# A change to a kernel

A Trainium2 kernel in raw Bass. Each change is traced through the code before it is run; then its result is given, and at the end why.

## The inputs

The reference program's inputs, by name, type and shape:

~~~text
x: float32 [6250, 64]
src: int32 [200000]
dst: int32 [200000]
edge_attr_16: float32 [200000, 16]
edge_attr_32: float32 [200000, 32]
L0_gnn_msg_w1: float32 [3, 144, 64]
L0_gnn_msg_b1: float32 [3, 64]
L0_gnn_msg_w2: float32 [3, 64, 64]
L0_gnn_msg_b2: float32 [3, 64]
L0_gnn_upd_w: float32 [3, 128, 64]
L0_gnn_upd_b: float32 [3, 64]
L1_gnn_W_f: float32 [160, 64]
L1_gnn_b_f: float32 [64]
L1_gnn_W_s: float32 [160, 64]
L1_gnn_b_s: float32 [64]
L1_gnn_gamma: float32 [64]
L1_gnn_beta: float32 [64]
L3_gnn_u: float32 [256, 64]
L3_gnn_W1: float32 [96, 128]
L3_gnn_b1: float32 [128]
L3_gnn_W2: float32 [192, 64]
L3_gnn_b2: float32 [64]
~~~

## The kernel

This version passes the check below. Parts that the changes do not touch are left out, as marked.

~~~python
from contextlib import ExitStack, contextmanager
import concourse.bass as bass
from concourse import mybir
F32 = mybir.dt.float32
I32 = mybir.dt.int32
BF16 = mybir.dt.bfloat16
FP16 = mybir.dt.float16
ALU = mybir.AluOpType
ACT = mybir.ActivationFunctionType
AX = mybir.AxisListType.X
P = 128
N = 6250
E = 200000
D = 64
E16, E32 = 16, 32
# ... lines 16 to 18 left out
NW = -(-N // P)
NPAD = NW * P
LASTW = N - (NW - 1) * P
GT = 4
GE = GT * P
RUNS = (E + (GT - 1) * NW * NW) // GT
NG = -(-(RUNS + NW * (P - 1)) // P)
NG += -NG % 8
NS = NG * GE
NRUN = NG * P
CF = E // P
TAIL = E - P * CF
OC = 8
NOCT = -(-(CF + 1) // OC)
C = NOCT * OC
LAST = CF - (NOCT - 1) * OC
assert 0 <= LAST < OC and TAIL > 0 and NOCT % 2 == 0
WB = 52
PADKEY = 60 * P
assert NW <= WB < PADKEY // P
RW = 56
SRC_F, DST_F, SRC_I, DST_I, HERE, THERE = range(6)
A16, A32 = 6, 6 + E16
# ... lines 42 to 45 left out
FILL = 114
assert (NS // P) % FILL == 0
def build(nc, x, src, dst, ea16, ea32, w1, b1, w2, b2, wu, bu, wf, bf, ws, bs, gamma, beta, v1, c1, v2, c2, out):
    ctx = ExitStack()
    def sb(name, shape, dt=F32):
        return ctx.enter_context(nc.sbuf_tensor(name, shape, dt))
    stage_sems = [[]]
    def sem(name):
        stage_sems[-1].append(nc.alloc_semaphore(name))
        return stage_sems[-1][-1]
    @contextmanager
    def new_stage():
        stage_sems.append([])
        yield
        nc.clear_and_free_semaphores(stage_sems.pop())
        nc.all_engine_barrier()
    def dram(name, shape, dt=F32):
        return nc.dram_tensor(name, shape, dt, kind="Internal").ap()
    with ctx:
        by_src = dram("by_src", [NS, RW])
# ... lines 66 to 71 stand in the diff
        iota_f = sb("iota_f", [P, P])
        iota_b = sb("iota_b", [P, P], BF16)
        ident = sb("ident", [P, P])
        ident_b = sb("ident_b", [P, P], BF16)
# ... lines 76 to 80 left out
        window_of = sb("window_of", [1, 2, 4 * P], I32)
        window_base = sb("window_base", [P, 2, 4 * P])
# ... lines 83 to 104 left out
        banks = [ctx.enter_context(nc.psum_tensor(f"bank{i}", [P, 512], F32)) for i in range(7)]
        bank_bf = ctx.enter_context(nc.psum_tensor("bank_bf", [P, 1024], BF16))
# ... lines 107 to 109 left out
        def then(dve, ins):
            vector_count[0] += 1
            ins.then_inc(vector_step, 1)
            dve.wait_ge(vector_step, vector_count[0])
        def rolling(eng, steps, width, last_lag, tick):
            lead = -(-(width + last_lag) // width)
            whole = steps // width
            def at(i, k):
                def part(lag):
                    s = i * width + (k - lag)
                    if isinstance(i, int) and not 0 <= s < steps:
                        return None
                    return (k - lag) % width, s, i * width + (k - lag + 1), i + ((k - lag) // width + 1)
# ... lines 123 to 130 left out
        def at_least(eng, s, value, scale=1):
            if isinstance(value, int) and value <= 0:
                return
            eng.wait_ge(s, value * scale)
        def by_slot(eng, steps, width, f):
            for h in range(width):
                f(h, 0)
            with eng.Fori(1, steps // width) as i:
                for h in range(width):
                    f(h, i)
            for h in range(steps % width):
                f(h, steps // width)
        order = ExitStack()
        def ob(name, shape, dt=F32):
            return order.enter_context(nc.sbuf_tensor(name, shape, dt))
# ... lines 146 to 150 left out
        hots = [ob(f"hots{k}", [P, 2 * OC, WB], BF16) for k in range(2)]
# ... lines 152 to 164 left out
        before = ob("before", [P, 4, NW])
# ... lines 166 to 171 left out
        fill = ob("fill", [P, FILL, RW])
# ... lines 173 to 187 left out
        filled, filled_dst = sem("filled"), sem("filled_dst")
# ... lines 189 to 196 left out
        with ExitStack() as stack:
# ... lines 198 to 228 left out
            def _(sp):
# ... lines 230 to 234 left out
                def spread(v):
# ... lines 236 to 271 left out
                for o in range(2):
# ... lines 273 to 278 left out
                    sp.dma_start(window_of[:, o, :], window_row[o]).then_inc(windows_out[o], 16)
                    sp.dma_start(window_base[:, o, :], base_row[o].broadcast_to([P, 4 * P])).then_inc(windows_out[o], 16)
                    sp.wait_ge(windows_out[o], 64)
            @block.scalar
# ... lines 283 to 292 stand in the diff
                then(dve, dve.memset(keys_i[0][:, CF:C], PADKEY))
                dve.memset(keys_i[1][:, CF:C], PADKEY).then_inc(keys_in, 1)
                dve.memset(place[:], 0.0)
                then(dve, dve.memset(tables[0][:], 0.0))
# ... lines 297 to 418 left out
        def sort_edges():
            rec = [ob(f"sort_rec{h}", [P, OC, RW]) for h in range(2)]
            st16 = [ob(f"st16_{h}", [P, OC, E16]) for h in range(2)]
            st32 = [ob(f"st32_{h}", [P, OC, E32]) for h in range(2)]
            slots = [ob(f"slots{h}", [P, OC], I32) for h in range(2)]
# ... lines 424 to 427 left out
            here = ob("here", [P, 4, 2])
# ... lines 429 to 444 left out
            def compared(t):
                bank, at, width = blocks[t]
                return same[bank][:, at:at + width]
            with nc.Block() as block:
                @block.sync
                def _(sp):
                    def load(h, i):
                        at_least(sp, copied[h], 4 * i)
                        cols = bass.ds((2 * i + h) * OC, OC)
                        sp.dma_start(st16[h][:], e16_c[:, cols, :]).then_inc(staged[h], 16)
                        sp.dma_start(st32[h][:], e32_c[:, cols, :]).then_inc(staged[h], 16)
# ... lines 456 to 459 left out
                    sp.dma_start(st32[h][0:TAIL, LAST, :], ea32[P * CF:, :]).then_inc(tail_in, 16)
                    sp.wait_ge(tail_in, 32)
                    cols = slice((steps - 1) * OC, (steps - 1) * OC + LAST)
                    sp.dma_start(st16[h][:, 0:LAST, :], e16_c[:, cols, :]).then_inc(staged[h], 16)
# ... lines 464 to 469 stand in the diff
                        act.activation(r[:, :, THERE], ones[:, 0:OC], ACT.Copy, scale=0.0).then_inc(s["constant"], 1)
                    act.wait_ge(s["constant"], 2)
                    def tick(part):
                        if p := part(0):
# ... lines 474 to 476 left out
                            act.activation(hots_t[h][:], bank_bf[0:2 * WB, :], ACT.Copy).then_inc(s["turned_sb"], 1)
                        if p := part(0):
# ... lines 479 to 481 left out
                            cols = bass.ds(st * OC, OC)
                            act.activation(rec[h][:, :, A16:A16 + E16], st16[h][:], ACT.Copy).then_inc(copied[h], 1)
                            act.activation(rec[h][:, :, A32:A32 + E32], st32[h][:], ACT.Copy).then_inc(copied[h], 1)
                            act.activation(rec[h][:, :, SRC_F:DST_F + 1], both_f[:, cols, :], ACT.Copy).then_inc(copied[h], 1)
# ... lines 486 to 524 left out
                def _(dve):
# ... lines 526 to 573 left out
                    def tick(part):
                        if p := part(0):
                            h, st, n, nth = p
                            at_least(dve, s["hots_turned"], n - 2)
                            at_least(dve, s["picked"], 2 * (n - 2))
                            window_hots(dve, hots[h], st * OC).then_inc(s["hots_ready"], 1)
                        if p := part(1):
                            h, st, n, nth = p
                            for u in range(2):
                                grow(n, u)
                                rank_low(h, n, u)
                                pick(h, n, u)
                                settle(h, n, nth, u)
                    rolling(dve, steps, 2, 1, tick)
                @block.tensor
                def _(pe):
                    def tick(part):
# ... lines 591 to 598 left out
                        if p := part(0):
                            h, st, n, nth = p
                            pe.wait_ge(s["turned_sb"], n)
                            for u in range(2):
# ... lines 603 to 610 left out
                                cols = hots_t[h][:, 4 * u * P:4 * (u + 1) * P]
                                for t in range(4):
                                    to, width = compared(t), (t + 1) * P
                                    pe.matmul(to, lhsT=cols[:, t * P:width], rhs=cols[:, 0:width], start=True, stop=False,
                                              skip_group_check=True)
# ... lines 616 to 620 left out
                                for c in range(4):
                                    for q in range(2):
                                        last = pe.matmul(looked[u][:, c * 2 * NW:(c + 1) * 2 * NW],
                                                         lhsT=cols[0:WB, c * P:(c + 1) * P],
                                                         rhs=tables[u][:, q, :, :].rearrange("p o w -> p (o w)"),
# ... lines 626 to 631 stand in the diff
            steps = NG // MG
            rec = [ob(f"move_rec{h}", [P, MG, GT * RW]) for h in range(W)]
            ids_i = ob("run_ids_i", [P, MG], I32)
            spare = ob("spare", [P, MG])
# ... lines 636 to 642 stand in the diff
            runs_out = by_dst.rearrange("(r j) f -> r (j f)", j=GT)
            with nc.Block() as block:
                @block.sync
# ... lines 646 to 654 stand in the diff
                    def write(h, i):
                        n = i * W + h + 1
                        pool.wait_ge(s["noted"], n)
                        pool.wait_ge(s["aimed"], n)
                        pool.sem_inc(turn, 1)
                        for g in range(MG):
                            pool.indirect_dma_start(
                                out=runs_out, out_offset=bass.IndirectOffsetOnAxis(ap=target[h][:, g:g + 1], axis=0),
                                in_=rec[h][:, g, :], in_offset=None).then_inc(moved[h], 16)
                    pool.wait_ge(filled_dst, 16 * (NS // P // FILL))
                    by_slot(pool, steps, W, write)
                    for h in range(W):
                        pool.wait_ge(moved[h], 16 * MG * len(range(h, steps, W)))
                @block.vector
                def _(dve):
                    dve.wait_ge(s["ids"], 1)
                    then(dve, dve.tensor_copy(spare[:], ids_i[:]))
                    def aim(h, i):
                        n = i * W + h + 1
                        dve.wait_ge(rec_in[h], 16 * (i + 1))
                        at_least(dve, s["aimed"], n - 1)
                        at_least(dve, s["next"], n - 1)
                        dve.scalar_tensor_tensor(out=past[:], in0=rec[h][:, :, SRC_F], scalar=0.0, in1=spare[:],
                                                 op0=ALU.is_lt, op1=ALU.mult).then_inc(s["past"], 1)
                        dve.tensor_copy(here[:], rec[h][:, :, HERE].bitcast(I32)).then_inc(s["here"], 1)
                        dve.tensor_scalar(rec[h][:, :, THERE].bitcast(I32), spare[:], float(-NRUN), None,
                                          ALU.add).then_inc(s["noted"], 1)
                        dve.wait_ge(s["past"], n)
                        dve.wait_ge(s["here"], n)
# ... lines 684 to 689 stand in the diff
            sort_edges()
        with new_stage():
            move_runs()
        order.close()
        far_rows = sb("far_rows", [P, WC, 2 * D])
        NEARB = sb("NEARB", [P, NW, 3, 2 * D], BF16)
        ACC2 = sb("ACC2", [P, NW, E32 + 1])
        NEAR = sb("NEAR", [P, NW, 2 * D])
        ACC = sb("ACC", [P, NW, D])
        H = sb("H", [P, NW, D])
# ... lines 700 to 702 left out
        S = NEAR[:, :, 0:D]
# ... lines 704 to 729 left out
        def split(dve, rows, width):
            for q in range(3):
                then(dve, dve.tensor_copy(NEARB[:, :, q, 0:width], rows))
                if q < 2:
                    then(dve, dve.tensor_tensor(rows, rows, NEARB[:, :, q, 0:width], ALU.subtract))
# ... lines 735 to 737 left out
                def _(dve):
                    steps(dve)
                @block.scalar
                def _(act):
                    take_roots(act)
        def linear(name, weight, width, k_rows, near, near_width, far=None):
            staged, turned = sem(name + "_staged"), sem(name + "_turned")
            turned_in, product, taken = sem(name + "_turned_in"), sem(name + "_product"), sem(name + "_taken")
            far_ready, far_out = sem(name + "_far_ready"), sem(name + "_far_out")
# ... lines 747 to 751 left out
            with nc.Block() as block:
                @block.vector
                def _(dve):
                    def put(i, n, first):
                        if not first:
                            dve.wait_ge(turned, i)
                        dve.tensor_copy(stage[:, :, 0:D], H[:, bass.ds(i * WC, WC), :]).then_inc(staged, 1)
                        if both == 2:
                            dve.tensor_copy(stage[:, :, D:], ACC[:, bass.ds(i * WC, WC), :]).then_inc(staged, 1)
                    put(0, 1, True)
                    with dve.Fori(1, NWC) as i:
                        put(i, i + 1, False)
# ... lines 764 to 781 left out
                def _(act):
                    def go(i, n, first):
# ... lines 784 to 790 left out
                        for q, (a, b) in enumerate(parts):
                            rows = banks[2 + q][:, 0:(b - a) * width].rearrange("p (j f) -> p j f", f=width)
# ... lines 793 to 801 left out
                if far is not None:
                    @block.sync
                    def _(sp):
                        rows = far.rearrange("(w p) f -> p w f", p=P)
                        with sp.Fori(0, NWC) as i:
                            sp.wait_ge(far_ready, (i + 1) * len(parts))
                            sp.dma_start(rows[:, bass.ds(i * WC, WC), :],
                                         far_rows[:, :, 0:far_width]).then_inc(far_out, 16)
                        sp.wait_ge(far_out, 16 * NWC)
        act_mark = sb("act_mark", [P, 1])
        bn = sb("bn", [P, 3, D])
        edge = ExitStack()
        WG = 4
        W2 = 8
        def eb(name, shape, dt=F32, slots=1):
            return [edge.enter_context(nc.sbuf_tensor(f"{name}{h}", shape, dt)) for h in range(slots)]
        rec = eb("rec", [P, 2, GT, RW], F32, WG)
        far_in = eb("far_in", [P, 2 * GT, D], F32, WG)
        onehot = eb("onehot", [P, 2 * GT, P], BF16, WG)
        onehot_t = eb("onehot_t", [P, 2 * GT, P], BF16)
        key_in = eb("key_in", [P, 2 * GT, 4], BF16)
        e_flat = eb("e_flat", [P, P])
        e_t = eb("e_t", [P, P], F32, 2)
        z, = eb("z", [P, 2 * GT, D])
        zz, = eb("zz", [P, 2 * GT, D])
        zr, = eb("zr", [P, 2 * GT, D])
        zr_t, = eb("zr_t", [P, GT, P])
        biased, = eb("biased", [P, 2 * GT, D])
        v, = eb("v", [P, 2 * GT, D])
# ... lines 831 to 853 stand in the diff
                "key_ready", "onehot_ready", "e_ready", "turned", "turned_sb", "h_ps", "z_ready", "square1", "sum1",
                "var1", "root1", "relu_ready", "relu_turned", "relu_t", "v_ps", "bias_ready", "epsvar", "v_ready",
                "square2", "sum2", "var2", "root2", "rec2", "m_ready", "piece0", "rest", "piece1", "piece2", "acc_ps",
                "acc_first", "acc_added")}
            rec_in = [sem(f"rec_in{h}_l{l}") for h in range(WG)]
            far_ready = [sem(f"far_ready{h}_l{l}") for h in range(WG)]
            BE, BH, BR, BV, BA = banks[1], banks[2], banks[3], banks[4], banks[5]
            BO = bank_bf
            with nc.Block() as block:
                @block.sync
                def _(sp):
                    def load(h, i):
                        st = i * WG + h
                        at_least(sp, s["onehot_ready"], st - WG + 1)
                        at_least(sp, s["e_ready"], st - WG + 1)
                        at_least(sp, s["z_ready"], st - WG + 1)
                        sp.dma_start(rec[h][:].rearrange("p g j f -> p g (j f)"),
                                     slot_rows[0][:, bass.ds(2 * st, 2), :]).then_inc(rec_in[h], 16)
                    by_slot(sp, steps, WG, load)
                @block.gpsimd
                def _(pool):
                    def gather(h, i):
                        pool.wait_ge(rec_in[h], 16 * (i + 1))
                        at_least(pool, s["z_ready"], i * WG + h - WG + 1)
                        pool.sem_inc(turn, 1)
                        for t in range(2 * GT):
                            pool.indirect_dma_start(
                                out=far_in[h][:, t, :], out_offset=None, in_=table,
                                in_offset=bass.IndirectOffsetOnAxis(
                                    ap=rec[h][:, t // GT, t % GT, SRC_I:SRC_I + 1].bitcast(I32), axis=0),
                            ).then_inc(far_ready[h], 16)
                    by_slot(pool, steps, WG, gather)
                @block.vector
                def _(dve):
                    def tick(part):
# ... lines 889 to 1067 left out
        def arrived(eng, dma_sems, h, nth, parts=1):
            eng.wait_ge(dma_sems[h], nth * 16 * parts)
        def gate_pass():
# ... lines 1071 to 1076 left out
            BH, BA = [banks[2], banks[3]], [banks[4], banks[5]]
# ... lines 1078 to 1089 left out
            with nc.Block() as block:
                @block.sync
                def _(sp):
                    def load(h, i):
                        st = i * W2 + h
                        at_least(sp, s["onehot_ready"], st - W2 + 1)
                        at_least(sp, s["e_ready"], st - W2 + 1)
                        at_least(sp, s["z_ready"], st - W2 + 1)
                        sp.dma_start(recb[h].rearrange("p j f -> p (j f)"),
                                     slot_rows[1][:, bass.ds(st, 1), :].rearrange("p a f -> p (a f)")
                                     ).then_inc(rec_in[h], 16)
                    by_slot(sp, steps, W2, load)
                @block.gpsimd
                def _(pool):
                    def gather(h, i):
                        pool.wait_ge(rec_in[h], 16 * (i + 1))
                        at_least(pool, s["z_ready"], i * W2 + (h - 4 + 1))
                        pool.sem_inc(turn, 1)
                        for t in range(GT):
                            pool.indirect_dma_start(
                                out=far_in[h % 4][:, 2 * t:2 * t + 2, :].rearrange("p t f -> p (t f)"), out_offset=None,
                                in_=table2, in_offset=bass.IndirectOffsetOnAxis(
                                    ap=recb[h][:, t, DST_I:DST_I + 1].bitcast(I32), axis=0)).then_inc(far_ready[h], 16)
                    by_slot(pool, steps, W2, gather)
# ... lines 1114 to 1164 left out
                            dve.tensor_tensor(row, row, BA[h % 2][:, 0:D], ALU.add).then_inc(s["acc_added"], 1)
# ... lines 1166 to 1203 left out
                def _(pe):
                    def tick(part):
# ... lines 1206 to 1210 left out
                        if p := part(1):
# ... lines 1212 to 1215 left out
                            bank = BH[h % 2]
# ... lines 1217 to 1223 left out
                        if p := part(0):
                            h, st, n, nth = p
                            pe.wait_ge(s["e_ready"], n)
                            at_least(pe, s["turned_sb"], n - 2)
                            pe.transpose(BE[h % 2], e_flat[0][:], ident[:])
                            pe.wait_ge(s["onehot_ready"], n)
                            for t in range(GT):
# ... lines 1231 to 1242 stand in the diff
                def _(sp):
                    def load(h, i):
                        st = i * WG + h
                        at_least(sp, s["acc_ps"], st - WG + 1)
                        sp.dma_start(rec[h][:].rearrange("p g j f -> p g (j f)"),
                                     slot_rows[0][:, bass.ds(2 * st, 2), :]).then_inc(rec_in[h], 16)
                    by_slot(sp, steps, WG, load)
                @block.gpsimd
                def _(pool):
                    def gather(h, i):
# ... lines 1253 to 1264 stand in the diff
                    def tick(part):
                        if p := part(0):
# ... lines 1267 to 1280 stand in the diff
                                 for g in range(2)]
                            dve.wait_ge(s["acc_ps"], n)
                            for g in range(2):
                                row = ACC[:, bass.ds(w[g], 1), :].rearrange("p a f -> p (a f)")
                                mark = s["acc_added" if g else "acc_first"]
                                dve.tensor_tensor(row, row, banks[2 * (h % 2)][:, g * D:(g + 1) * D], ALU.add).then_inc(mark, 1)
                                dve.wait_ge(mark, n)
                                if with_edges:
                                    row = ACC2[:, bass.ds(w[g], 1), :].rearrange("p a f -> p (a f)")
                                    mark = s["acc2_added" if g else "acc2_first"]
                                    dve.tensor_tensor(row, row, banks[2 * (h % 2) + 1][:, g * EW:(g + 1) * EW], ALU.add).then_inc(mark, 1)
                                    dve.wait_ge(mark, n)
                    rolling(dve, steps, WG, 2, tick)
                @block.tensor
                def _(pe):
# ... lines 1296 to 1314 stand in the diff
        for l in range(LAYERS):
            with new_stage():
                linear(f"tables{l}", wtab[:, l, :], 2 * D, D, NEAR, D, table)
            def before_edges(dve, l=l):
                then(dve, dve.tensor_tensor(S, S, over(biases[:, l, :]), ALU.add))
                split(dve, S, D)
# ... lines 1321 to 1337 left out
        def before_gate(dve):
            then(dve, dve.tensor_tensor(
                NEAR[:], NEAR[:], gate_bias[:].rearrange("p k f -> p (k f)").rearrange("p (a f) -> p a f", a=1)
                .broadcast_to([P, NW, 2 * D]), ALU.add))
            split(dve, NEAR[:], 2 * D)
            then(dve, dve.memset(ACC[:], 0.0))
        node_block(before_gate)
# ... lines 1345 to 1355 stand in the diff
                for n in range(2):
                    pe.wait_ge(bn_asked, n + 1)
                    pe.matmul(banks[n][:, 0:D], lhsT=ones[:], rhs=bn[:, n, :], start=True, stop=True).then_inc(bn_done, 1)
            @block.vector
            def _(dve):
                dve.tensor_reduce(bn[:, 0, :], ACC[:].rearrange("p w f -> p f w"), AX, ALU.add).then_inc(bn_asked, 1)
# ... lines 1362 to 1366 left out
                dve.tensor_reduce(bn[:, 1, :], S.rearrange("p w f -> p f w"), AX, ALU.add).then_inc(bn_asked, 1)
                dve.wait_ge(bn_done, 2)
                then(dve, dve.tensor_scalar(bn[:, 2, :], banks[1][:, 0:D], 1.0 / N, EPS, ALU.mult, ALU.add))
                root(dve, bn[:, 2, :])
                then(dve, dve.reciprocal(bn[:, 2, :], bn[:, 2, :]))
                then(dve, dve.tensor_tensor(bn[:, 2, :], bn[:, 2, :], gb[:, 0, :], ALU.mult))
                then(dve, dve.tensor_tensor(ACC[:], ACC[:], over(bn[:, 2, :]), ALU.mult))
                then(dve, dve.tensor_tensor(ACC[:], ACC[:], over(gb[:, 1, :]), ALU.add))
# ... lines 1375 to 1405 stand in the diff
        out_done = sem("out_done")
        stage2 = sb("stage2", [P, WC, E32 + 1])
        stage2_t = sb("stage2_t", [E32 + 1, WC, P])
        acc_t = sb("acc_t", [D, WC, P])
        hidden_t = sb("hidden_t", [P, WC, P])
        HALVES = [(0, 4), (4, WC)]
        EW = E32 + 1
        with nc.Block() as block:
            @block.vector
            def _(dve):
                def put(i, n, first):
                    if not first:
                        dve.wait_ge(turned, i)
                        dve.wait_ge(turned2, i)
                    dve.tensor_copy(stage[:, :, 0:D], H[:, bass.ds(i * WC, WC), :]).then_inc(staged, 1)
                    dve.tensor_copy(stage[:, :, D:], ACC[:, bass.ds(i * WC, WC), :]).then_inc(staged, 1)
                    dve.tensor_copy(stage2[:], ACC2[:, bass.ds(i * WC, WC), :]).then_inc(staged, 1)
                    dve.wait_ge(product, n)
                    dve.tensor_tensor(S[:, bass.ds(i * WC, WC), :], X[:, bass.ds(i * WC, WC), :],
                                      banks[6][:, 0:WC * D].rearrange("p (j f) -> p j f", f=D),
                                      ALU.add).then_inc(summed, 1)
# ... lines 1427 to 1459 left out
            def _(act):
                with act.Fori(0, NWC) as i:
                    n = i + 1
                    act.wait_ge(turned, n)
                    act.wait_ge(turned2, n)
                    for q, (a, b) in enumerate(HALVES):
                        act.activation(stage_t[0:D, a:b, :].rearrange("p j f -> p (j f)"),
                                       banks[q][0:D, 0:(b - a) * P], ACT.Copy).then_inc(turned_in, 1)
                        act.activation(acc_t[:, a:b, :].rearrange("p j f -> p (j f)"),
                                       banks[q][D:P, 0:(b - a) * P], ACT.Copy).then_inc(turned_in, 1)
                        act.activation(stage2_t[:, a:b, :].rearrange("p j f -> p (j f)"),
                                       banks[2 + q][0:EW, 0:(b - a) * P], ACT.Copy).then_inc(turned_in, 1)
                    act.wait_ge(hidden, n)
                    for q, (a, b) in enumerate(HALVES):
                        act.activation(hidden_t[:, a:b, :].rearrange("p j f -> p (j f)"),
                                       banks[4 + q][:, 0:(b - a) * P], ACT.Copy).then_inc(hidden_in, 1)
            @block.sync
            def _(sp):
# ... lines 1478 to 1484 stand in the diff
def kernel(**inputs):
    import numpy as _np
    import concourse.bacc as _bacc
    from concourse import mybir as _mybir
# ... lines 1489 to 1499 left out
~~~

## The check

Each version is built for the chip and then run in the instruction-level simulator with its race detector on. The run must end, and the outputs must be finite and agree with the reference within bounds. A version can fail by a data race, a semaphore race, a deadlock, NaN or inf, wrong values, a read of memory that it has not written, or a refusal by the build. The simulator fills memory that was never written with NaN and refuses most reads of bytes that still belong to an earlier tile. The race detector takes semaphore waits and drains, with what follows from them, as order. Queue order serves between TensorE's matmuls and transposes, except in the row-tile case below; on another engine it does not order a compute instruction's write after an earlier compute instruction's read, whatever the distance. It also counts as data races, when nothing orders them, two engines on one PSUM bank and 32-partition quadrant, reads included; two matmuls from different row tiles of one tiling mode into one bank and quadrant; and two Pool instructions in which different Q7 cores both read or both write the same 16 partitions, the cores being counted from each operand's start partition. A wait on an engine's compute instruction covers its earlier compute instructions. Most reads of SBUF or PSUM bytes last written under another tensor's name are refused, padding included.

## Change 1, to the kernel above

~~~diff
--- before.py
+++ after.py
@@ -66,6 +66,8 @@
         by_dst = dram("by_dst", [2 * NS, RW])
         table = dram("table", [NPAD, D])
         table2 = dram("table2", [NPAD, 2 * D])
+        src_hots_t = dram("src_hots_t", [NG * P, GE], BF16)
+        spread = dram("spread", [NRUN, GT * 3 * D], BF16)
         base_row = [dram(f"base_row{k}", [1, 4 * P]) for k in range(2)]
         window_row = [dram(f"window_row{k}", [1, 4 * P], I32) for k in range(2)]
         X = sb("X", [P, NW, D])
@@ -283,10 +285,9 @@
             def _(act):
                 rows = NS // P
                 act.wait_ge(fill_ready, 1)
-                for target, done in ((by_src, filled), (by_dst[0:NS, :], filled_dst)):
-                    for k in range(rows // FILL):
-                        act.dma_start(target.rearrange("(p r) f -> p r f", p=P)[:, k * FILL:(k + 1) * FILL, :],
-                                      fill[:]).then_inc(done, 16)
+                for k in range(rows // FILL):
+                    act.dma_start(by_src.rearrange("(p r) f -> p r f", p=P)[:, k * FILL:(k + 1) * FILL, :],
+                                  fill[:]).then_inc(filled, 16)
                 act.wait_ge(filled, 16 * (rows // FILL))
             @block.vector
             def _(dve):
@@ -464,6 +465,9 @@
                     sp.dma_start(st32[h][:, 0:LAST, :], e32_c[:, cols, :]).then_inc(staged[h], 16)
                 @block.scalar
                 def _(act):
+                    for k in range(NS // P // FILL):
+                        act.dma_start(by_dst[0:NS, :].rearrange("(p r) f -> p r f", p=P)[:, k * FILL:(k + 1) * FILL, :],
+                                      fill[:]).then_inc(filled_dst, 16)
                     for r in rec:
                         act.activation(r[:, :, ONE], ones[:, 0:OC], ACT.Copy)
                         act.activation(r[:, :, NIL], ones[:, 0:OC], ACT.Copy, scale=0.0)
@@ -626,6 +630,15 @@
                                                          start=q == 0, stop=q == 1, skip_group_check=True)
                                 last.then_inc(s["looked"], 1)
                     rolling(pe, steps, 2, 0, tick)
+        def keys_in_window(dve, to, keys, order_, first, groups):
+            n = groups * GT
+            base = window_base[:, order_, bass.ds(first, groups)].rearrange("p (g a b) -> p g a b", a=1, b=1)
+            return dve.tensor_tensor(to[:, 0:n, :].rearrange("p (g j) c -> p g j c", g=groups), keys,
+                                     base.broadcast_to([P, groups, GT, 4]), ALU.subtract)
+        def one_hots(dve, to, key, n):
+            cols = iota_b[:].rearrange("p (a q c) -> p a q c", a=1, c=4).broadcast_to([P, n, P // 4, 4])
+            keys = key[:, 0:n, :].rearrange("p t (a c) -> p t a c", a=1).broadcast_to([P, n, P // 4, 4])
+            return dve.tensor_tensor(to[:, 0:n, :].rearrange("p t (q c) -> p t q c", c=4), cols, keys, ALU.is_equal)
         def move_runs():
             MG = 4
             W = 4
@@ -636,7 +649,13 @@
             past = ob("past", [P, MG])
             here = ob("here_f", [P, MG])
             target = [ob(f"target{h}", [P, MG], I32) for h in range(W)]
-            s = {n: sem(f"move_{n}") for n in ("ids", "past", "here", "noted", "aimed", "next")}
+            key_in = ob("move_key_in", [P, MG * GT, 4], BF16)
+            hot = [ob(f"move_hot{k}", [P, 2 * GT, P], BF16) for k in range(2)]
+            hot_t = [ob(f"move_hot_t{k}", [P, 2, GE], BF16) for k in range(2)]
+            turned = [bank_bf[:], banks[6][:].bitcast(BF16)]
+            s = {n: sem(f"move_{n}") for n in ("ids", "past", "here", "noted", "aimed", "next", "key", "hot",
+                                               "turned", "hot_t")}
+            written = [sem(f"move_written{k}") for k in range(2)]
             rec_in = [sem(f"move_rec_in{h}") for h in range(W)]
             moved = [sem(f"moved{h}") for h in range(W)]
             runs_in = by_src.rearrange("(g p j) f -> p g (j f)", p=P, j=GT)
@@ -646,9 +665,31 @@
                 def _(sp):
                     def load(h, i):
                         at_least(sp, moved[h], 16 * MG * i)
+                        at_least(sp, s["key"], (i - 1) * W + h + 1)
                         sp.dma_start(rec[h][:], runs_in[:, bass.ds((i * W + h) * MG, MG), :]).then_inc(rec_in[h], 16)
                     by_slot(sp, steps, W, load)
                     block_weights(sp)
+                @block.scalar
+                def _(act):
+                    def put(k, i):
+                        act.wait_ge(s["turned"], 2 * i + k + 1)
+                        at_least(act, written[k], 16 * i)
+                        act.activation(hot_t[k][:].rearrange("p g s -> p (g s)"), turned[k], ACT.Copy).then_inc(s["hot_t"], 1)
+                        act.wait_ge(s["hot_t"], 2 * i + k + 1)
+                        act.dma_start(src_hots_t.rearrange("(g p) s -> p g s", p=P)[:, bass.ds(2 * (2 * i + k), 2), :],
+                                      hot_t[k][:]).then_inc(written[k], 16)
+                    by_slot(act, NG // 2, 2, put)
+                    for k in range(2):
+                        act.wait_ge(written[k], 16 * (NG // 4))
+                @block.tensor
+                def _(pe):
+                    def turn_hot(k, i):
+                        pe.wait_ge(s["hot"], 2 * i + k + 1)
+                        at_least(pe, s["hot_t"], 2 * i + k - 1)
+                        for t in range(2 * GT):
+                            last = pe.transpose(turned[k][:, t * P:(t + 1) * P], hot[k][:, t, :], ident_b[:])
+                        last.then_inc(s["turned"], 1)
+                    by_slot(pe, NG // 2, 2, turn_hot)
                 @block.gpsimd
                 def _(pool):
                     pool.iota(ids_i[:], pattern=[[P, MG]], base=NRUN, channel_multiplier=1).then_inc(s["ids"], 1)
@@ -684,6 +725,13 @@
                         dve.tensor_tensor(target[h][:], here[:], past[:], ALU.add).then_inc(s["aimed"], 1)
                         dve.wait_ge(s["noted"], n)
                         dve.tensor_scalar(spare[:], spare[:], float(MG * P), None, ALU.add).then_inc(s["next"], 1)
+                        at_least(dve, s["hot"], 2 * (n - 1))
+                        keys_in_window(dve, key_in, rec[h][:].rearrange("p g (j f) -> p g j f", j=GT)[
+                            :, :, :, SRC_F:SRC_F + 1].broadcast_to([P, MG, GT, 4]), 1, (n - 1) * MG, MG).then_inc(s["key"], 1)
+                        dve.wait_ge(s["key"], n)
+                        for k in range(2):
+                            at_least(dve, s["turned"], 2 * (n - 2) + k + 1)
+                            one_hots(dve, hot[k], key_in[:, 2 * GT * k:2 * GT * (k + 1), :], 2 * GT).then_inc(s["hot"], 1)
                     by_slot(dve, steps, W, aim)
                     centre_weights(dve)
         with new_stage():
@@ -831,23 +879,12 @@
         vv, = eb("vv", [P, 2 * GT, D])
         pieces = [eb(f"pieces{k}_", [P, 2 * GT, D], BF16)[0] for k in range(3)]
         stat = eb("stat", [P, 6, 2 * GT], F32, WG)
-        key_f32, = eb("key_f32", [P, 2 * GT])
-        hot_f32 = eb("hot_f32", [P, 2 * GT, P], F32, 2)
         slot_rows = {0: by_dst[0:NS, :].rearrange("(g p j) f -> p g (j f)", p=P, j=GT),
                      1: by_src.rearrange("(g p j) f -> p g (j f)", p=P, j=GT)}
         def per_tile(x_, n, width):
             return x_.rearrange("p (t a) -> p t a", a=1).broadcast_to([P, n, width])
         def flat(x_):
             return x_[:].rearrange("p t f -> p (t f)")
-        def keys_in_window(dve, to, keys, order_, first, groups):
-            n = groups * GT
-            base = window_base[:, order_, bass.ds(first, groups)].rearrange("p (g a b) -> p g a b", a=1, b=1)
-            return dve.tensor_tensor(to[:, 0:n, :].rearrange("p (g j) c -> p g j c", g=groups), keys,
-                                     base.broadcast_to([P, groups, GT, 4]), ALU.subtract)
-        def one_hots(dve, to, key, n):
-            cols = iota_b[:].rearrange("p (a q c) -> p a q c", a=1, c=4).broadcast_to([P, n, P // 4, 4])
-            keys = key[:, 0:n, :].rearrange("p t (a c) -> p t a c", a=1).broadcast_to([P, n, P // 4, 4])
-            return dve.tensor_tensor(to[:, 0:n, :].rearrange("p t (q c) -> p t q c", c=4), cols, keys, ALU.is_equal)
         def mpnn_pass(l):
             steps = NG // 2
             s = {n: sem(f"{n}_l{l}") for n in (
@@ -1231,12 +1268,85 @@
                                 last = pe.transpose(BO[h % 2][:, t * P:(t + 1) * P], hot[h][:, t, :], ident_b[:])
                             last.then_inc(s["turned"], 1)
                     rolling(pe, steps, W2, 5, tick)
-        def sum_pass(name, with_edges):
+        def spread_pass(name, hots_in, rows_out):
+            steps = NG // 2
+            s = {n: sem(f"{name}_spread_{n}") for n in ("expanded", "act_out", "dve_out")}
+            hot_in = [sem(f"{name}_hot_in{h}") for h in range(WG)]
+            written = [sem(f"{name}_written{h}") for h in range(WG)]
+            pairs = [banks[k][:] for k in range(7)] + [bank_bf[:].bitcast(F32)]
+            hots = src_hots_t.rearrange("(g p) s -> p g s", p=P)
+            rows = spread.rearrange("(g p) f -> p g f", p=P)
+            def pair(h, k):
+                return pairs[4 * (h % 2) + k][:, 0:6 * D]
+            def pair_out(h, k):
+                return flat(rows_out[h])[:, 6 * D * k:6 * D * (k + 1)]
+            with nc.Block() as block:
+                @block.sync
+                def _(sp):
+                    def tick(part):
+                        if p := part(3):
+                            h, st, n, nth = p
+                            sp.wait_ge(s["act_out"], 2 * n)
+                            sp.dma_start(rows[:, bass.ds(2 * st, 1), :], rows_out[h][:, 0:GT, :].rearrange(
+                                "p (a j) f -> p a (j f)", a=1)).then_inc(written[h], 16)
+                            sp.wait_ge(s["dve_out"], 2 * n)
+                            sp.dma_start(rows[:, bass.ds(2 * st + 1, 1), :], rows_out[h][:, GT:, :].rearrange(
+                                "p (a j) f -> p a (j f)", a=1)).then_inc(written[h], 16)
+                        if p := part(0):
+                            h, st, n, nth = p
+                            at_least(sp, s["expanded"], 4 * (n - WG))
+                            sp.dma_start(hots_in[h][:], hots[:, bass.ds(2 * st, 2), :]).then_inc(hot_in[h], 16)
+                    rolling(sp, steps, WG, 3, tick)
+                    for h in range(WG):
+                        sp.wait_ge(written[h], 32 * (steps // WG))
+                @block.tensor
+                def _(pe):
+                    def tick(part):
+                        if p := part(1):
+                            h, st, n, nth = p
+                            w = [pe.value_load(window_of[0:1, 1, bass.ds(2 * st + g, 1)], min_val=0, max_val=NW - 1)
+                                 for g in range(2)]
+                            arrived(pe, hot_in, h, nth)
+                            for k in range(4):
+                                if k < 2:
+                                    at_least(pe, s["act_out"], 2 * (n - 3) + k + 1)
+                                else:
+                                    at_least(pe, s["dve_out"], 2 * (n - 3) + k - 1)
+                                for i in range(2):
+                                    t = 2 * k + i
+                                    last = pe.matmul(pair(h, k)[:, 3 * D * i:3 * D * (i + 1)].rearrange("p (q f) -> p q f", q=3),
+                                                     lhsT=hots_in[h][:, t // GT, (t % GT) * P:(t % GT + 1) * P],
+                                                     rhs=NEARB[:, bass.ds(w[t // GT], 1), :, 0:D].rearrange("p a q f -> p (a q) f"),
+                                                     start=True, stop=True, skip_group_check=True)
+                                last.then_inc(s["expanded"], 1)
+                    rolling(pe, steps, WG, 1, tick)
+                @block.scalar
+                def _(act):
+                    def tick(part):
+                        if p := part(1):
+                            h, st, n, nth = p
+                            at_least(act, written[h], 32 * (nth - 1))
+                            for k in range(2):
+                                act.wait_ge(s["expanded"], 4 * (n - 1) + k + 1)
+                                act.activation(pair_out(h, k), pair(h, k), ACT.Copy).then_inc(s["act_out"], 1)
+                    rolling(act, steps, WG, 1, tick)
+                @block.vector
+                def _(dve):
+                    def tick(part):
+                        if p := part(1):
+                            h, st, n, nth = p
+                            at_least(dve, written[h], 32 * (nth - 1))
+                            for k in range(2, 4):
+                                dve.wait_ge(s["expanded"], 4 * (n - 1) + k + 1)
+                                dve.tensor_copy(pair_out(h, k), pair(h, k)).then_inc(s["dve_out"], 1)
+                    rolling(dve, steps, WG, 1, tick)
+        def sum_pass(name, with_edges, rec, onehot, key_in, rows_out, rest_e, last_e):
             steps = NG // 2
             s = {n: sem(f"{name}_{n}") for n in (
-                "key_ready", "onehot_ready", "acc_ps", "acc_first", "acc_added", "acc2_first", "acc2_added")}
+                "key_ready", "onehot_ready", "acc_ps", "acc_first", "acc_added", "acc2_first", "acc2_added",
+                "rest_e", "last_e")}
             rec_in = [sem(f"{name}_rec_in{h}") for h in range(WG)]
-            far_ready = [sem(f"{name}_far_ready{h}") for h in range(WG)]
+            rows_ready = [sem(f"{name}_rows_ready{h}") for h in range(WG)]
             EW = E32 + 1
             with nc.Block() as block:
                 @block.sync
@@ -1253,12 +1363,12 @@
                         pool.wait_ge(rec_in[h], 16 * (i + 1))
                         at_least(pool, s["acc_ps"], i * WG + h - WG + 1)
                         pool.sem_inc(turn, 1)
-                        for t in range(2 * GT):
+                        for g in range(2):
                             pool.indirect_dma_start(
-                                out=far_in[h][:, t, :], out_offset=None, in_=table,
-                                in_offset=bass.IndirectOffsetOnAxis(
-                                    ap=rec[h][:, t // GT, t % GT, SRC_I:SRC_I + 1].bitcast(I32), axis=0),
-                            ).then_inc(far_ready[h], 16)
+                                out=rows_out[h][:, g * GT:(g + 1) * GT, :].rearrange("p j f -> p (j f)"), out_offset=None,
+                                in_=spread, in_offset=bass.IndirectOffsetOnAxis(
+                                    ap=rec[h][:, g, 0, THERE:THERE + 1].bitcast(I32), axis=0),
+                            ).then_inc(rows_ready[h], 16)
                     by_slot(pool, steps, WG, gather)
                 @block.vector
                 def _(dve):
@@ -1267,14 +1377,22 @@
                             h, st, n, nth = p
                             arrived(dve, rec_in, h, nth)
                             at_least(dve, s["onehot_ready"], n - 1)
-                            base = window_base[:, 0, bass.ds(2 * st, 2)].rearrange("p (g a) -> p g a", a=1)
-                            dve.tensor_tensor(key_f32[:].rearrange("p (g j) -> p g j", g=2), rec[h][:, :, :, DST_F],
-                                              base.broadcast_to([P, 2, GT]), ALU.subtract).then_inc(s["key_ready"], 1)
+                            keys_in_window(dve, key_in[0], rec[h][:, :, :, DST_F:DST_F + 1].broadcast_to([P, 2, GT, 4]),
+                                           0, 2 * st, 2).then_inc(s["key_ready"], 1)
                             dve.wait_ge(s["key_ready"], n)
-                            at_least(dve, s["acc_ps"], n - 2)
-                            dve.tensor_tensor(hot_f32[h % 2][:], iota_f[:].rearrange("p (a n) -> p a n", a=1)
-                                              .broadcast_to([P, 2 * GT, P]), per_tile(key_f32[:], 2 * GT, P),
-                                              ALU.is_equal).then_inc(s["onehot_ready"], 1)
+                            at_least(dve, s["acc_ps"], n - WG)
+                            one_hots(dve, onehot[h], key_in[0], 2 * GT).then_inc(s["onehot_ready"], 1)
+                            if with_edges:
+                                e = rec[h][:, :, :, A32:A32 + E32]
+                                top = rec[h][:].bitcast(BF16)[:, :, :, 2 * A32 + 1:2 * (A32 + E32):2]
+                                at_least(dve, s["last_e"], n - 2)
+                                dve.tensor_tensor(rest_e[h % 2][:].rearrange("p (g j) f -> p g j f", g=2), e, top,
+                                                  ALU.subtract).then_inc(s["rest_e"], 1)
+                                dve.wait_ge(s["rest_e"], n)
+                                at_least(dve, s["acc_ps"], n - 2)
+                                dve.tensor_tensor(last_e[h % 2][:], rest_e[h % 2][:],
+                                                  rest_e[h % 2][:].bitcast(BF16)[:, :, 1:2 * E32:2],
+                                                  ALU.subtract).then_inc(s["last_e"], 1)
                         if p := part(2):
                             h, st, n, nth = p
                             w = [dve.value_load(window_of[0:1, 0, bass.ds(2 * st + g, 1)], min_val=0, max_val=NW - 1)
@@ -1296,19 +1414,32 @@
                     def tick(part):
                         if p := part(1):
                             h, st, n, nth = p
-                            hot = hot_f32[h % 2]
+                            hot = onehot[h]
                             pe.wait_ge(s["onehot_ready"], n)
                             at_least(pe, s["acc2_added" if with_edges else "acc_added"], n - 2)
-                            arrived(pe, rec_in, h, nth)
-                            for g in range(2 if with_edges else 0):
-                                for j in range(GT):
-                                    pe.matmul(banks[2 * (h % 2) + 1][:, g * EW:(g + 1) * EW], lhsT=hot[:, g * GT + j, :],
-                                              rhs=rec[h][:, g, j, A32:A32 + EW], start=(j == 0), stop=(j == GT - 1))
-                            arrived(pe, far_ready, h, nth, 2 * GT)
+                            if with_edges:
+                                arrived(pe, rec_in, h, nth)
+                                pe.wait_ge(s["last_e"], n)
+                                first = rec[h][:].bitcast(BF16)
+                                second = rest_e[h % 2][:].bitcast(BF16)
+                                bank = banks[2 * (h % 2) + 1]
+                                for g in range(2):
+                                    for j in range(GT):
+                                        t, at = g * GT + j, g * EW
+                                        pe.matmul(bank[:, at:at + EW], lhsT=hot[:, t, :],
+                                                  rhs=first[:, g, j, 2 * A32 + 1:2 * (A32 + EW):2],
+                                                  start=(j == 0), stop=False, skip_group_check=True)
+                                        pe.matmul(bank[:, at:at + E32], lhsT=hot[:, t, :], rhs=second[:, t, 1:2 * E32:2],
+                                                  start=False, stop=False, skip_group_check=True)
+                                        pe.matmul(bank[:, at:at + E32], lhsT=hot[:, t, :], rhs=last_e[h % 2][:, t, :],
+                                                  start=False, stop=(j == GT - 1), skip_group_check=True)
+                            arrived(pe, rows_ready, h, nth, 2)
                             for g in range(2):
                                 for j in range(GT):
-                                    last = pe.matmul(banks[2 * (h % 2)][:, g * D:(g + 1) * D], lhsT=hot[:, g * GT + j, :],
-                                                     rhs=far_in[h][:, g * GT + j, :], start=(j == 0), stop=(j == GT - 1))
+                                    for q in range(3):
+                                        last = pe.matmul(banks[2 * (h % 2)][:, g * D:(g + 1) * D], lhsT=hot[:, g * GT + j, :],
+                                                         rhs=rows_out[h][:, g * GT + j, q * D:(q + 1) * D],
+                                                         start=(j == 0 and q == 0), stop=(j == GT - 1 and q == 2))
                             last.then_inc(s["acc_ps"], 1)
                     rolling(pe, steps, WG, 1, tick)
         node_block(lambda dve: norm_relu(dve, H[:], X[:]))
@@ -1345,11 +1476,7 @@
         with new_stage():
             gate_pass()
         bn_asked, bn_done = sem("bn_asked"), sem("bn_done")
-        table_ready, table_out = sem("table_ready"), sem("table_out")
-        def send_state(sp, n):
-            sp.wait_ge(table_ready, n)
-            sp.dma_start(table.rearrange("(w p) f -> p w f", p=P), H[:]).then_inc(table_out, 16)
-            sp.wait_ge(table_out, 16 * n)
+        table_out = sem("table_out")
         with nc.Block() as block:
             @block.tensor
             def _(pe):
@@ -1375,31 +1502,44 @@
                 then(dve, dve.tensor_tensor(ACC[:], ACC[:], H[:], ALU.add))
                 then(dve, dve.tensor_tensor(X[:], X[:], ACC[:], ALU.add))
                 norm_relu(dve, H[:], X[:])
-                dve.memset(ACC[:], 0.0).then_inc(table_ready, 1)
+                then(dve, dve.tensor_copy(S, H[:]))
+                split(dve, S, D)
+                then(dve, dve.memset(ACC[:], 0.0))
             @block.scalar
             def _(act):
                 take_roots(act)
-            @block.sync
-            def _(sp):
-                send_state(sp, 1)
+        edge.close()
+        sums = ExitStack()
+        def ab(name, shape, dt=F32, slots=1):
+            return [sums.enter_context(nc.sbuf_tensor(f"{name}{h}", shape, dt)) for h in range(slots)]
+        hots_in = ab("hots_in", [P, 2, GE], BF16, WG)
+        rows_out = ab("rows_out", [P, 2 * GT, 3 * D], BF16, WG)
+        rec = ab("sum_rec", [P, 2, GT, RW], F32, WG)
+        onehot = ab("sum_onehot", [P, 2 * GT, P], BF16, WG)
+        key_in = ab("sum_key_in", [P, 2 * GT, 4], BF16)
+        rest_e = ab("rest_e", [P, 2 * GT, E32], F32, 2)
+        last_e = ab("last_e", [P, 2 * GT, E32], BF16, 2)
         with new_stage():
-            sum_pass("sum", False)
+            spread_pass("sum", hots_in, rows_out)
+        with new_stage():
+            sum_pass("sum", False, rec, onehot, key_in, rows_out, rest_e, last_e)
         with nc.Block() as block:
             @block.vector
             def _(dve):
                 then(dve, dve.tensor_tensor(X[:], X[:], ACC[:], ALU.add))
                 norm_relu(dve, H[:], X[:])
                 then(dve, dve.memset(ACC2[:], 0.0))
-                dve.memset(ACC[:], 0.0).then_inc(table_ready, 1)
+                then(dve, dve.tensor_copy(S, H[:]))
+                split(dve, S, D)
+                then(dve, dve.memset(ACC[:], 0.0))
             @block.scalar
             def _(act):
                 take_roots(act)
-            @block.sync
-            def _(sp):
-                send_state(sp, 2)
         with new_stage():
-            sum_pass("last", True)
-        edge.close()
+            spread_pass("last", hots_in, rows_out)
+        with new_stage():
+            sum_pass("last", True, rec, onehot, key_in, rows_out, rest_e, last_e)
+        sums.close()
         staged, turned, turned_in = sem("out_staged"), sem("out_turned"), sem("out_turned_in")
         turned2, turned2_in = sem("out_turned2"), sem("out_turned2_in")
         hidden, hidden_in, product, summed = sem("out_hidden"), sem("out_hidden_in"), sem("out_product"), sem("out_summed")
@@ -1478,7 +1618,7 @@
                 sp.wait_ge(out_done, 1)
                 sp.dma_start(out[0:(NW - 1) * P, :].rearrange("(w p) f -> p w f", p=P), S[:, 0:NW - 1, :]).then_inc(table_out, 16)
                 sp.dma_start(out[(NW - 1) * P:, :], S[0:LASTW, NW - 1, :]).then_inc(table_out, 16)
-                sp.wait_ge(table_out, 64)
+                sp.wait_ge(table_out, 32)
 _INS = ['x', 'src', 'dst', 'edge_attr_16', 'edge_attr_32', 'L0_gnn_msg_w1', 'L0_gnn_msg_b1', 'L0_gnn_msg_w2',
         'L0_gnn_msg_b2', 'L0_gnn_upd_w', 'L0_gnn_upd_b', 'L1_gnn_W_f', 'L1_gnn_b_f', 'L1_gnn_W_s', 'L1_gnn_b_s',
         'L1_gnn_gamma', 'L1_gnn_beta', 'L3_gnn_W1', 'L3_gnn_b1', 'L3_gnn_W2', 'L3_gnn_b2']
~~~

### Trace

1. The diff, hunk by hunk.
   - DRAM `src_hots_t` [58368, 512] and `spread` [58368, 768], both BF16, are added.
   - The fill of `by_dst` moves to the scalar queue of `sort_edges`; semaphore `filled_dst`.
   - `keys_in_window` and `one_hots` move earlier.
   - `move_runs` gains `key_in`, `hot`, `hot_t`, `turned` on `bank_bf` and `banks[6]`, and semaphores key, hot, turned, hot_t, `written`, with new scalar and tensor blocks.
   - `key_f32` and `hot_f32` go.
   - `spread_pass` is new, on all eight banks.
   - `sum_pass` gathers `spread` rows by THERE, uses BF16 one-hots, and splits the edge features into `rest_e` and `last_e`.
   - `send_state` goes; S is split into NEARB; `edge` closes earlier; a `sums` pool opens.
   - The final wait on `table_out` becomes 32.

2. Constants: NW = 49, RUNS = 51800, NG = 456, NS = 233472, NRUN = 58368, NS//P//FILL = 16. `move_runs` has 114 steps (28 rounds of 4, then 2). The spread and sum passes have 228 steps, 57 rounds of 4.

3. Can a run move reach `by_dst` before its fill? The scalar queue issues 16 DMAs into `filled_dst`, and Pool still holds `pool.wait_ge(filled_dst, 16 * (NS // P // FILL))`, that is 256, before any write. `fill` was ready in an earlier block. Closed.

4. `move_runs`, vector side. At n = 1 every new at_least is non-positive and skipped. At n = 2, `key_in` is rewritten after hot ≥ 2, and hot[0] after turned ≥ 1, which is its previous use. At n = 114, hot ≥ 226 and turned ≥ 225 and 226. These are exact. `rec[h]` is reloaded only after key ≥ (i-1)*4+h+1, which covers the new read of SRC_F, as well as `moved[h]`.

5. `move_runs`, tensor and scalar side. Item m = 2i+k uses `turned[k]`; the transposes wait for hot_t ≥ m-1, the copy of item m-2. The copy waits for turned ≥ m+1 and written[k] ≥ 16i, so the previous DMA out of `hot_t[k]` has landed. The DMA waits for hot_t ≥ m+1. The final wait of 16*114 per slot covers all 228 stores. Eight 128-column BF16 transposes fill one 2 KiB bank. A unit-step, even run that starts on a 4-byte boundary puts every element at its own address by the Trainium skill's PSUM page. `centre_weights` and `block_weights` are left out; the printed lines show no other use of the two banks in that block.

6. Does THERE index `spread` correctly? `noted` writes spare - NRUN, which is (n-1)*512 + 128g + p, in the record's j = 0 row. `spread` rows are "(g p) f" over the same groups. The sum pass reads `rec[h][:, g, 0, THERE:THERE + 1]`. They match. The fill's THERE is set in left-out lines.

7. `spread_pass`. Step n uses four banks by h%2. The matmuls for k < 2 wait for act_out ≥ 2(n-3)+k+1, and those for k ≥ 2 for dve_out ≥ 2(n-3)+k-1: the copies of step n-2 out of the same bank. Each copy waits for expanded ≥ 4(n-1)+k+1. A pair is 384 floats, 1536 bytes, in one bank, and no two engines meet there. `hots_in[h]` reloads after expanded ≥ 4(n-4). `rows_out[h]` is rewritten after 32*(nth-1), both stores. The sync tick stores step n-3 and then loads n; step n's copies need the store of n-4, issued one tick earlier. No cycle forms, and the last wait of 32*57 drains everything.

8. Values: `one_hots` transposed has the node on partitions, so lhsT selects NEARB rows, three BF16 pieces of S, and each product is a copy. S is copied from H before `split` consumes it, so H survives. NEARB is written under its own name before the pass.

9. Space: `sums` holds 8192 + 12288 + 7168 + 8192 + 64 + 2048 + 1024 = 38976 bytes. The closed `edge` pool's printed tensors alone exceed that. The growth in `move_runs`, about 8.3 KiB, cannot be set against a total from the printed lines. `table_out` now receives only the two output DMAs, 32.

10. `sum_pass`, gather side. `rows_out[h]` is refilled after acc_ps ≥ n-4; two DMAs give 32 per use, and the tensor engine waits `arrived(pe, rows_ready, h, nth, 2)`. `onehot[h]` has four slots and waits for acc_ps ≥ n-4. Both are matched to their depth.

11. `rest_e` has two slots, h%2, used again every two steps. Its readers are two: the vector instruction that makes `last_e`, and the tensor engine, through `second = rest_e[h % 2][:].bitcast(BF16)` in `rhs=second[:, t, 1:2 * E32:2]`. Is the tensor reader of step n-2 finished when step n writes? Before the write stands `at_least(dve, s["last_e"], n - 2)`, which covers only the vector reader. The line `at_least(dve, s["acc_ps"], n - 2)` stands after the write, before `last_e`.

12. Other waits could supply the order, so they are followed. In the same tick, `at_least(dve, s["acc_ps"], n - WG)` gives only n-4. The preceding tick's `part(2)` handled step n-3 and waited for acc_ps ≥ n-3. The wait on rec_in for step n derives from a load that waited for acc_ps ≥ n-4. The strongest known value is n-3, one short. The vector engine's own acc2 increments give no more.

13. Trips by hand in the "last" pass, the only one with `with_edges` true. At n = 1 and 2 the vector engine writes rest_e[0] and rest_e[1]. At n = 3, last_e ≥ 1 is met by its own earlier instruction, acc_ps ≥ -1 is skipped, and no `part(2)` has run. It writes rest_e[0], while tensor step 1 may still be reading that slot or may not have begun. At n = 100 only acc_ps ≥ 97 is known, and step 98 is the reader of that slot. At n = 228, 225 is known and 226 is needed. The tensor engine's wait on last_e ≥ n-2 orders the older write before its read, but nothing orders the read before the newer write. The Trainium skill's architecture overview says engines run in parallel and synchronize only through semaphores, so the pair is unordered on every schedule.

14. The remaining new accesses in this pass. `last_e[h % 2]` is written after acc_ps ≥ n-2, which is exact. The first strided operand takes 33 upper halves, ending with the ones column inside RW. The two column groups in a bank run one after the other, so the second group's start flag clears bits of a finished sum only.

15. Weighing: the moves, the spread pass and the gather close. The write of `rest_e` against the tensor read of step n-2 lacks any ordering edge from n = 3 on, independent of timing; wrong values could follow but would come behind the detector's report. The forecast is a data race on `rest_e` in the "last" sum pass.

Verdict before the run: it fails with a data race (chance of passing: 4 in 100).

### Result

The version failed with a data race.

~~~text
RaceCondition: Single-core race (core 0)
WRITE(rest_e0) without proper synchronization with prior op READ(rest_e0) which is PE instruction #81439, but this WRITE is only synchronized with PE instructions through #81437.
Prior Instruction I-21387 :  PE Matmult out=[dt.float32@bank1_set:[[512, 128], [1, 32]]] in=[dt.bfloat16@rest_e0_set+1:[[512, 128], [2, 32]], dt.bfloat16@sum_onehot0_set:[[1024, 128], [1, 128]]] start_tensor_calc=False stop_tensor_calc=False tile_size=(128, 128) tile_position=(0, 0) 
Current Instruction I-20576 : DVE TensorTensor wait:S[last_last_e]>=1 out=[dt.float32@rest_e0_set:[[256, 128], [1, 256]]] in=[dt.float32@sum_rec2_set+22:[[448, 128], [56, 8], [1, 32]], dt.bfloat16@sum_rec2_set+45:[[896, 128], [112, 8], [2, 32]]] op=AluOpType.subtract  update:S[last_rest_e]++1
~~~

## Trying a fix

Steps 11 to 13 found it: the vector write of `rest_e0` at n = 3 (`S[last_last_e]>=1`, `sum_rec2`) is unordered after PE #81439, step 1's first read of that slot. The vector engine's order reaches only #81437. The wait for acc_ps ≥ n-2 must precede this write.

~~~diff
--- before.py
+++ after.py
@@ -1387,8 +1387,8 @@
                                 top = rec[h][:].bitcast(BF16)[:, :, :, 2 * A32 + 1:2 * (A32 + E32):2]
                                 at_least(dve, s["last_e"], n - 2)
+                                at_least(dve, s["acc_ps"], n - 2)
                                 dve.tensor_tensor(rest_e[h % 2][:].rearrange("p (g j) f -> p g j f", g=2), e, top,
                                                   ALU.subtract).then_inc(s["rest_e"], 1)
                                 dve.wait_ge(s["rest_e"], n)
-                                at_least(dve, s["acc_ps"], n - 2)
                                 dve.tensor_tensor(last_e[h % 2][:], rest_e[h % 2][:],
                                                   rest_e[h % 2][:].bitcast(BF16)[:, :, 1:2 * E32:2],
~~~

The last matmul of step n-2 raises acc_ps to n-2 after every read of that `rest_e` slot, so the moved wait orders those reads before the write. It still precedes the write of `last_e`. The vector engine already made this wait in the same tick, before anything step n-2 needs, so no new cycle forms, and no count or space changes. The remaining risk is a fault or a value error that the race report hid. Chance of passing: 90 in 100.

The patched version passed the check.

The run confirms that the moved wait closes the race and that the count, the space and the output values hold in the simulator; the patched version was not run on a chip. The patch cures the fault. It gives up only the overlap of the `rest_e` write with the matmuls of step n-2. Two slots do not allow that overlap up to the last read of `rest_e`; the `ACC` matmuls that follow do not read it, but `acc_ps` is raised only after them. The try's words "before anything step n-2 needs" have the order reversed: all that the matmuls of step n-2 wait for from the vector engine is issued in its earlier ticks, before this wait, and that is why no cycle forms. The `last_e` wait that it keeps orders nothing that the `acc_ps` wait does not.

## Why change 1 failed

The rule is that engines are ordered only through semaphores (the Trainium skill's architecture overview), so an overwrite of a slot that another engine reads has to follow, directly or through other semaphores, a count that is raised only after that engine's last read of the slot. Before the change the edge-feature matmuls read `rec[h]` directly, and its reload waited for `acc_ps`. On a chip the hazard is equally real: the vector engine could replace the remainders before PE reads them and give wrong sums (not run).

The trace in hindsight. The forecast was right. Steps 11 to 13 decided it: the `rest_e` reuse, its PE reader, the wait on the wrong semaphore, and n = 3 as the first trip, which the message confirms. Step 12's bound of n-3 agrees with the code.

Step 9 is false where it says "The growth in `move_runs`, about 8.3 KiB": `move_key_in` takes 128 bytes, the two `move_hot` 4096 and the two `move_hot_t` 4096, together 8320 bytes, or 8.1 KiB. The build got past the space check, which settles its doubt about the total.

Steps 5 and 6 rested on left-out lines, as they state. The patched version keeps the lines that they trace, and its pass bears out both.

To carry over. When a reused buffer gains a reader on a second engine, check that a wait before its overwrite is met, directly or through other semaphores, only after that engine's last read of the slot, and that the wait stands before the first overwritten buffer, not after it.
